# Overlap of the layer-1 tail with the first shared FFN tiles, extra TensorE warm-up matmuls, and a GpSimd share of the placement one-hots

A Trainium2 kernel in raw Bass, reviewed for correctness before it was run.

## The reference

~~~python
import numpy as np
import jax
import jax.numpy as jnp
def _softmax(x, axis=-1):
    return jax.nn.softmax(x, axis=axis)
def _gelu(x):
    return jax.nn.gelu(x, approximate=True)
def _silu(x):
    return jax.nn.silu(x)
def _sigmoid(x):
    return jax.nn.sigmoid(x)
def _layernorm(x, axis=-1, eps=1e-05):
    m = jnp.mean(x, axis=axis, keepdims=True)
    v = jnp.var(x, axis=axis, keepdims=True)
    return (x - m) / jnp.sqrt(v + eps)
def _scatter_add(tgt, idx, src, axis=0):
    return tgt.at[idx].add(src)
def _segment_sum(src, seg, n):
    return jax.ops.segment_sum(src, seg, n)
kernel_name = 'mk_xattn_ffn_d1_seqx_r8_3afa29'
def setup_inputs(seed: int=0):
    np.random.seed(seed)
    _w = jnp.asarray
    def _rec_inputs():
        import jax
        import jax.numpy as jnp
        _rk = jax.random.key(seed)
        x = -0.000125 + 0.9999 * jax.random.normal(jax.random.fold_in(_rk, 1), (4, 256, 256), jnp.float32)
        _lenS = 256 - jax.random.randint(jax.random.fold_in(_rk, 7), (4,), 0, max(1, 256 // 4) + 1, jnp.int32)
        _lenS2 = 256 - jax.random.randint(jax.random.fold_in(_rk, 8), (4,), 0, max(1, 256 // 4) + 1, jnp.int32)
        itok_BxS_13_99985 = jax.random.randint(jax.random.fold_in(_rk, 11), (4, 256), 13, 99986, jnp.int32)
        _ctx_2048P = jax.random.normal(jax.random.fold_in(_rk, 12), (4, 16, 256), jnp.float32)
        _ctx_2048c = jax.random.dirichlet(jax.random.fold_in(_rk, 512), 0.3 * jnp.ones((16,), jnp.float32), (4, 256))
        _ctx_2048t = jnp.einsum('bsk,bkd->bsd', _ctx_2048c, _ctx_2048P)
        _ctx_2048t = _ctx_2048t * jax.lax.rsqrt(jnp.mean(jnp.square(_ctx_2048t)) + 1e-12) * 0.953939
        ctx_2048 = 6.82029e-06 + 0.0200006 * (_ctx_2048t + 0.3 * jax.random.normal(jax.random.fold_in(_rk, 612), (4, 256, 256), jnp.float32))
        return (x, itok_BxS_13_99985, ctx_2048)
    x, itok_BxS_13_99985, ctx_2048 = _rec_inputs()
    def _L0_xattn_setup():
        import jax, jax.numpy as jnp
        import numpy as np
        B, S, D = (4, 512, 256)
        E = 4
        F = 1024 // E
        VOCAB = 12500
        key = jax.random.key(seed)
        k1, k2, k3, k4, k5 = jax.random.split(key, 5)
        hidden_states = jax.random.normal(k1, (B, S, D), dtype=jnp.float32)
        token_ids = jax.random.randint(k2, (B, S), 0, VOCAB, dtype=jnp.int64)
        Wg = jax.random.normal(k3, (E, F, D), dtype=jnp.float32) * 0.02
        Wu = jax.random.normal(k4, (E, F, D), dtype=jnp.float32) * 0.02
        Wd = jax.random.normal(k5, (E, D, F), dtype=jnp.float32) * 0.02
        return {'hidden_states': hidden_states, 'token_ids': token_ids, 'Wg': Wg, 'Wu': Wu, 'Wd': Wd}
    _L0_xattn_all = _L0_xattn_setup()
    _L0_xattn_in = {k: v for k, v in _L0_xattn_all.items() if k in ()}
    del _L0_xattn_all
    def _L0_ffn_setup():
        import jax, jax.numpy as jnp
        import numpy as np
        B, S, DIM = (2, 256, 256)
        E, K = (8, 2)
        H = DIM * 4 // 3
        key = jax.random.key(seed)
        ks = jax.random.split(key, 8)
        s = 0.02
        x = jax.random.normal(ks[0], (B, S, DIM), dtype=jnp.float32)
        sw1 = jax.random.normal(ks[1], (H, DIM), dtype=jnp.float32) * s
        sw2 = jax.random.normal(ks[2], (DIM, H), dtype=jnp.float32) * s
        sw3 = jax.random.normal(ks[3], (H, DIM), dtype=jnp.float32) * s
        ew1 = jax.random.normal(ks[4], (E, H, DIM), dtype=jnp.float32) * s
        ew2 = jax.random.normal(ks[5], (E, DIM, H), dtype=jnp.float32) * s
        ew3 = jax.random.normal(ks[6], (E, H, DIM), dtype=jnp.float32) * s
        wr = jax.random.normal(ks[7], (E, DIM), dtype=jnp.float32) * s
        return {'x': x, 'sw1': sw1, 'sw2': sw2, 'sw3': sw3, 'ew1': ew1, 'ew2': ew2, 'ew3': ew3, 'wr': wr}
    _L0_ffn_all = _L0_ffn_setup()
    _L0_ffn_in = {k: v for k, v in _L0_ffn_all.items() if k in ('sw1', 'sw2', 'sw3', 'ew1', 'ew2', 'ew3', 'wr')}
    del _L0_ffn_all
    return {'x': x, 'itok_BxS_13_99985': itok_BxS_13_99985, 'ctx_2048': ctx_2048, 'L0_ffn_sw1': _L0_ffn_in['sw1'], 'L0_ffn_sw2': _L0_ffn_in['sw2'], 'L0_ffn_sw3': _L0_ffn_in['sw3'], 'L0_ffn_ew1': _L0_ffn_in['ew1'], 'L0_ffn_ew2': _L0_ffn_in['ew2'], 'L0_ffn_ew3': _L0_ffn_in['ew3'], 'L0_ffn_wr': _L0_ffn_in['wr']}
def reference(x, itok_BxS_13_99985, ctx_2048, L0_ffn_sw1, L0_ffn_sw2, L0_ffn_sw3, L0_ffn_ew1, L0_ffn_ew2, L0_ffn_ew3, L0_ffn_wr):
    import jax
    import jax.numpy as jnp
    def _L0_xattn_ref(hidden_states, token_ids, Wg, Wu, Wd):
        import jax, jax.numpy as jnp
        import numpy as np
        B, S, D = (4, 512, 256)
        E = 4
        F = 1024 // E
        VOCAB = 12500
        tokens_per_expert = VOCAB // E
        tid = jnp.clip(token_ids, 0, VOCAB - 1)
        expert_ids = jnp.minimum(tid // tokens_per_expert, E - 1)
        out = jnp.zeros_like(hidden_states)
        for e in range(E):
            g = jax.nn.silu(jnp.einsum('bsd,fd->bsf', hidden_states, Wg[e]))
            u = jnp.einsum('bsd,fd->bsf', hidden_states, Wu[e])
            y = jnp.einsum('bsf,df->bsd', g * u, Wd[e])
            out = jnp.where((expert_ids == e)[..., None], y, out)
        return out
    def _L0_ffn_ref(x, sw1, sw2, sw3, ew1, ew2, ew3, wr):
        import jax, jax.numpy as jnp
        import numpy as np
        B, S, DIM = (2, 256, 256)
        E, K = (8, 2)
        H = DIM * 4 // 3
        shared = jax.nn.silu(x @ sw1.T) * (x @ sw3.T) @ sw2.T
        logits = x @ wr.T
        probs = jax.nn.softmax(logits, axis=-1)
        top_p, top_i = jax.lax.top_k(probs, K)
        top_p = top_p / jnp.sum(top_p, axis=-1, keepdims=True)
        gates = jnp.sum(jax.nn.one_hot(top_i, E, dtype=x.dtype) * top_p[..., None], axis=-2)
        u = jnp.einsum('bsd,ehd->bseh', x, ew1)
        v = jnp.einsum('bsd,ehd->bseh', x, ew3)
        h = jax.nn.silu(u) * v
        eo = jnp.einsum('bseh,edh->bsed', h, ew2)
        return shared + jnp.einsum('bsed,bse->bsd', eo, gates)
    x = x + _L0_xattn_ref(_layernorm(x, axis=-1), itok_BxS_13_99985, ctx_2048, ctx_2048, ctx_2048)
    x = x + _L0_ffn_ref(_layernorm(x, axis=-1), L0_ffn_sw1, L0_ffn_sw2, L0_ffn_sw3, L0_ffn_ew1, L0_ffn_ew2, L0_ffn_ew3, L0_ffn_wr)
    return x
_drawn_inputs = setup_inputs
def setup_inputs(seed=0):
    import zlib
    import numpy as np
    out = dict(_drawn_inputs(seed))
    spreads = {}
    factors = {'L0_ffn_ew1': 4.108,
     'L0_ffn_ew2': 4.084,
     'L0_ffn_ew3': 4.066,
     'L0_ffn_wr': 4.71,
     'L0_ffn_sw1': 3.857,
     'L0_ffn_sw2': 3.371,
     'L0_ffn_sw3': 3.369}
    for name, (base, spread) in spreads.items():
        noise = np.random.default_rng([zlib.crc32(name.encode()), seed]).standard_normal(out[name].shape)
        drawn = base * np.exp(spread * noise) if base else spread * noise
        out[name] = jnp.asarray(drawn.astype(out[name].dtype))
    for name, factor in factors.items():
        out[name] = (out[name] * factor).astype(out[name].dtype)
    return out
~~~

## The kernel before

This version passed the check below.

Parts that the change does not touch are left out, as marked.

~~~python
from collections import namedtuple
from contextlib import ExitStack
import concourse.bass as bass
from concourse import mybir
P = 128
T = 1024
D = 256
KD = D // P
TT = T // P
CE = 4
VOCAB = 12500
VSTEP = VOCAB // CE
E = 8
TOPK = 2
H = D * 4 // 3
HP = H + H % 2
NHC = -(-H // P)
HC = [min(c * P, H - P) for c in range(NHC)]
LAST = H - (NHC - 1) * P
RT = (TOPK * T + E * (P - 1)) // P
NT = TT + RT
WARM = (32, 16, 24)
NX = 3
EPS = 1e-5
U1 = 2 * HP
UNITS = KD + 1
UNIT_AT = [u * U1 for u in range(UNITS)] + [KD * U1 + NHC * D]
BIG = 3.0e38
fp32 = mybir.dt.float32
f32r = mybir.dt.float32r
bf16 = mybir.dt.bfloat16
i32 = mybir.dt.int32
u32 = mybir.dt.uint32
ALU = mybir.AluOpType
ACT = mybir.ActivationFunctionType
AX = mybir.AxisListType.X
Tile = namedtuple("Tile", "n p before")
def tile(g, c):
    return Tile(g * 2 + c, c % 2, g + c // 2)
def build(nc, x_d, ids_d, ctx_d, w13_d, w2_d, wr_d, out_d):
    es = ExitStack()
    with es:
        def sb(name, shape, dt=fp32):
            return es.enter_context(nc.sbuf_tensor(name, shape, dt))
        def sem(name):
            return es.enter_context(nc.semaphore(name))
        x2_dram = nc.dram_tensor("x2_rows", (T, D), fp32).ap()
        h2_dram = nc.dram_tensor("h2_rows", (T, D), fp32).ap()
# ... lines 49 to 77 left out
        N_CONST = 8
# ... lines 79 to 120 left out
        C = TOPK * TT
# ... lines 122 to 134 left out
        ps = es.enter_context(nc.psum_tensor("ps", [P, 8, 512], fp32))
# ... lines 136 to 158 left out
        s_C1, s_hhi1, s_hlo1 = sem("hid_transposed1"), sem("hidT_hi1"), sem("hidT_lo1")
        s_D1, s_acc1, s_x2 = sem("down1"), sem("x2_partial"), sem("x2_ready")
        s_st2, s_mv2, s_h2 = sem("stats2"), sem("mv2"), sem("h2_ready")
        s_E1, s_h2T, s_F1, s_lg = sem("h2_transposed"), sem("h2T_copied"), sem("logits"), sem("logits_copied")
# ... lines 163 to 169 left out
        s_C, s_hhi, s_hlo = sem("hid_transposed"), sem("hidT_hi_done"), sem("hidT_lo_done")
        s_D, s_y = sem("down_done"), sem("y_ready")
        s_init = [sem("sums_started0"), sem("sums_started1")]
        s_spare = sem("spare_rows_written")
        s_added = sem("sum_added")
        s_dv = sem("vector_routing_step")
        s_taken, s_rank, s_te = sem("taken"), sem("ranked"), sem("tile_experts")
        s_max8, s_at8 = sem("top8"), sem("top8_at")
        s_sm, s_exp = sem("softmax_shifted"), sem("softmax_exp")
        s_place1h, s_tokens, s_gates3 = sem("place_onehots"), sem("tokens_laid_out"), sem("gates_laid_out")
        s_inv, s_invg = sem("slot_tokens_summed"), sem("slot_gates_summed")
        s_slots = sem("slots_ready")
        block = es.enter_context(nc.Block())
        def unit(u, part_, e):
            return part_[0][:, e, u * U1:(u + 1) * U1] if u < KD else part_[1][:, e, :]
        def pipeline(eng, first, lo, hi, end, count, step):
            def peeled(i):
                def at(k):
                    n = i + k
                    return Tile(n, n % 2, n // 2) if 0 <= n < count else None
                step(at)
            for i in range(first, lo):
                peeled(i)
            if hi > lo:
                with eng.Fori(lo // 2, hi // 2) as g:
                    for c in (0, 1):
                        step(lambda k: tile(g, c + k))
            for i in range(hi, end):
                peeled(i)
        HI, LO = (w13_hi, w2_hi), (w13_lo, w2_lo)
        @block.sync
        def _(sp):
            def load_expert(e):
                for u in range(UNITS):
                    if e > 0:
                        sp.wait_ge(s_ulo, (e - 1) * UNITS + u + 1)
                    if u < KD:
                        to = stage[:, UNIT_AT[u]:UNIT_AT[u + 1]].rearrange("p (a h) -> p a h", a=2)
                        sp.dma_start(to[:, :, 0:H], w13_d[e, u * P:(u + 1) * P, :, :]).then_inc(s_unit[u], 16)
                    else:
                        to = stage[:, UNIT_AT[u]:UNIT_AT[u + 1]].rearrange("p (c d) -> p c d", c=NHC)
                        full = w2_d[e, 0:(NHC - 1) * P, :].rearrange("(c p) d -> p c d", p=P)
# ... lines 212 to 217 left out
            for e in range(CE):
                cols = slice(e * D, (e + 1) * D)
                sp.dma_start(raw[:, :, cols], ctx_d.rearrange("(k p) n -> p k n", p=P)[:, :, cols]).then_inc(s_ctx[e], 16)
            sp.dma_start(rows[:, 1, :], x_d[P:2 * P, :]).then_inc(s_x[1], 16)
            for n in range(NX):
                sp.dma_start(x2[:, n, :], x_d[bass.ts(n, P), :]).then_inc(s_xres[n], 16)
            sp.dma_start(wr_sb[:, :, :], wr_d.rearrange("(k p) e -> p k e", p=P)).then_inc(s_wr, 16)
            sp.dma_start(out_d[T:T + P, :], x_d[0:P, :]).then_inc(s_spare, 16)
            sp.wait_ge(s_ctxlo, CE)
            for e in range(E):
                load_expert(e)
            sp.wait_ge(s_n1, TT)
            for p in (0, 1):
                sp.wait_ge(s_h2st[p], 16)
                load_rows(Tile(p, p, 0))
            load_expert(E)
            def load_residual(j):
                sp.dma_start(x2[:, j.p, :], x2_dram[bass.ts(j.n, P), :]).then_inc(s_res[j.p], 16)
            def shared(at):
                if at(2):
                    sp.wait_ge(s_A, at(0).n + 1)
                    load_rows(at(2))
                if j := at(-2):
                    sp.wait_ge(s_y, j.n + 1)
                    sp.dma_start(out_d[bass.ts(j.n, P), :], y_sb[:, j.p, :]).then_inc(s_init[j.p], 16)
                    if at(0):
                        load_residual(at(0))
            for p in (0, 1):
                sp.wait_ge(s_h2st[p], 16 * (TT // 2))
            for b in range(NX):
                sp.wait_ge(s_x2st[b], 16 * len(range(b, TT, NX)))
            for p in (0, 1):
                load_residual(Tile(p, p, 0))
            pipeline(sp, 0, 2, TT - 2, TT + 2, TT, shared)
            sp.wait_ge(s_added, 16 * RT)
        @block.gpsimd
        def _(pool):
            pool.memset(ones[:, :], 1.0).then_inc(s_ones, 1)
            one = dict(allow_small_or_imprecise_dtypes=True)
            pool.iota(iota[:, :], [[1, P]], base=0, channel_multiplier=0, **one).then_inc(s_iota, 1)
            pool.iota(part[:, :], [[1, 1]], base=0, channel_multiplier=1, **one).then_inc(s_iota, 1)
            pool.memset(minus_half[:, :], -0.5).then_inc(s_const, 1)
            pool.memset(ones8[:, :], 1.0).then_inc(s_const, 1)
            pool.memset(taken[:, TT, :], 0.0).then_inc(s_const, 1)
            pool.iota(spare[:, :], [[1, 1]], base=T + P, channel_multiplier=1, **one).then_inc(s_const, 1)
            pool.iota(nspare[:, :], [[1, 1]], base=-(T + P), channel_multiplier=-1, **one).then_inc(s_const, 1)
            pool.iota(tile1[:, :], [[1, TT]], base=1, channel_multiplier=0, **one).then_inc(s_const, 1)
            pool.iota(k128[:, :, :], [[0, E], [P, TT]], base=0, channel_multiplier=0, **one).then_inc(s_const, 1)
            pool.memset(base[:, 0:1], 0.0).then_inc(s_const, 1)
            def low(n):
                e, u = divmod(n, UNITS)
                pool.wait_ge(s_uhi, n + 1)
                pool.tensor_tensor(unit(u, LO, e), stage[:, UNIT_AT[u]:UNIT_AT[u + 1]],
                                   unit(u, HI, e).bitcast(fp32), ALU.subtract).then_inc(s_ulo, 1)
            last_lows = {E: [E * UNITS], E + 1: range(E * UNITS + 1, (E + 1) * UNITS)}
            pool.wait_ge(s_const, 1)
            for i in range(-2, TT + 2):
                if i == 0:
                    pool.wait_ge(s_ctxlo, CE)
                    pads = stage[:, 0:KD * U1].rearrange("p (m h) -> p m h", h=HP)[:, :, H:HP]
                    pool.memset(pads, 0.0).then_inc(s_pad, 1)
                    pool.memset(stage[0:P - LAST, UNIT_AT[-1] - D:], 0.0).then_inc(s_pad, 1)
                cols = [c for c, n in ((0, i - 2), (1, i + 2)) if 0 <= n < TT]
                if 0 in cols:
                    pool.wait_ge(s_var2, i - 1)
                if 1 in cols:
                    pool.wait_ge(s_var1, i + 3)
                cut = slice(cols[0], cols[-1] + 1)
                pool.tensor_tensor(rstd[:, i % 2, cut], var[:, i % 2, cut], minus_half[:, 0:len(cols)],
                                   ALU.pow).then_inc(s_rs, 1)
                for n in range(i * UNITS, (i + 1) * UNITS) if 0 <= i < E else last_lows.get(i, ()):
                    low(n)
            pool.wait_ge(s_slots, 2)
            for r in range(-2, RT + 3):
                if r + 2 < RT:
                    n = r + 2
                    pool.wait_ge(s_A, n + TT - 1)
                    pool.indirect_dma_start(out=rows[:, n % 2, :], out_offset=None, in_=h2_dram,
                                            in_offset=bass.IndirectOffsetOnAxis(ap=src[:, n:n + 1], axis=0),
                                            ).then_inc(s_gath[n % 2], 16)
                if r - 3 >= 0:
                    n = r - 3
                    pool.wait_ge(s_y, n + TT + 1)
                    if n == 0:
                        pool.wait_ge(s_spare, 16)
                        for p in (0, 1):
                            pool.wait_ge(s_init[p], 16 * (TT // 2))
                    else:
                        pool.wait_ge(s_added, n * 16)
                    pool.indirect_dma_start(out=out_d, in_=y_sb[:, n % 2, :], in_offset=None,
                                            out_offset=bass.IndirectOffsetOnAxis(ap=dst[:, n:n + 1], axis=0),
                                            compute_op=ALU.add).then_inc(s_added, 16)
        @block.scalar
        def _(act):
            def load_x(t):
                act.dma_start(rows[:, t % 2, :], x_d[bass.ts(t, P), :]).then_inc(s_x[t % 2], 16)
            def high(n):
                e, u = divmod(n, UNITS)
                act.wait_ge(s_unit[u], (16 if u < KD else 32) * (e + 1))
                act.activation(unit(u, HI, e), stage[:, UNIT_AT[u]:UNIT_AT[u + 1]], ACT.Copy).then_inc(s_uhi, 1)
            act.dma_start(ids[:, :], ids_d).then_inc(s_ids, 16)
# ... lines 319 to 325 left out
            for e in range(CE // 2):
                ctx_high(e)
            def ffn(at):
                if j := at(0):
                    act.wait_ge(s_B, j.n + 1)
                    if not (isinstance(j.n, int) and j.n == 0):
                        act.wait_ge(s_hid, j.n)
                    act.activation(silu[:, :], ps_up[j.p][:, 0, 0:HP], ACT.Silu).then_inc(s_silu, 1)
                if j := at(1):
                    act.wait_ge(s_A, j.n + 1)
                    act.activation(inT_hi[:, j.p, :], ps_in[:, 0:D], ACT.Copy).then_inc(s_hi, 1)
                if j := at(-1):
                    act.wait_ge(s_C, j.n + 1)
                    act.activation(hidT_hi[:, j.p, :], ps_hid[:, 0:NHC * P], ACT.Copy).then_inc(s_hhi, 1)
            for i in range(-1, TT + 3):
                a, b, c, e = i + 1, i, i - 1, i - 3
                if 0 <= c < TT:
                    act.wait_ge(s_C1, c + 1)
                    act.activation(hidT_hi[:, c % 2, 0:D], ps_hid[:, 0:D], ACT.Copy).then_inc(s_hhi1, 1)
                if i == TT:
                    ffn(lambda k: Tile(0, 0, 0) if k == 1 else None)
                if 0 <= e < TT:
                    act.wait_ge(s_h2, e + 1)
                    act.dma_start(h2_dram[bass.ts(e, P), :], h2[:, e % 2, :]).then_inc(s_h2st[e % 2], 16)
                    act.dma_start(x2_dram[bass.ts(e, P), :], x2[:, e % NX, :]).then_inc(s_x2st[e % NX], 16)
                if NX <= b - 1 < TT:
                    act.wait_ge(s_x2st[(b - 1) % NX], 16 * ((b - 1) // NX))
                    act.dma_start(x2[:, (b - 1) % NX, :], x_d[bass.ts(b - 1, P), :]).then_inc(s_xres[(b - 1) % NX], 16)
                if 0 <= i - 1 <= E:
                    high(i * UNITS - 1)
# ... lines 356 to 375 left out
                    act.wait_ge(s_pad, 2)
                if 0 <= i <= E:
                    high(i * UNITS)
                if 0 <= b < TT:
                    act.wait_ge(s_pick, b + 1)
                    act.activation(silu[:, 0:D], picked[:, :], ACT.Silu).then_inc(s_silu1, 1)
                if 0 <= i <= E:
                    for u in range(1, UNITS - 1):
                        high(i * UNITS + u)
            pipeline(act, 0, 2, 2, 2, NT, ffn)
            act.wait_ge(s_sm, 1)
            act.activation(sm[:, :, :], sm[:, :, :], ACT.Exp).then_inc(s_exp, 1)
            act.activation(warm[:, :], part[:, :], ACT.Silu)
            pipeline(act, 2, 2, NT - 1, NT + 1, NT, ffn)
        @block.vector
        def _(dve):
            steps = [0]
            def link(ins):
                steps[0] += 1
                ins.then_inc(s_dv, 1)
                dve.wait_ge(s_dv, steps[0])
            def stats1(n):
# ... lines 398 to 404 left out
                dve.wait_ge(s_mv1, n + 1)
                dve.tensor_scalar(var[:, p, 1:2], mv[:, p, 1:2], EPS, None, ALU.add).then_inc(s_var1, 1)
                yield
            def stats_h2(n):
                p = n % 2
                dve.wait_ge(s_x2, n + 1)
                dve.bn_stats(stats2[:, p, :], x2[:, n % NX, :]).then_inc(s_st2, 1)
                yield
# ... lines 413 to 415 left out
                dve.wait_ge(s_mv2, n + 1)
                dve.tensor_scalar(var[:, p, 0:1], mv2[:, p, 1:2], EPS, None, ALU.add).then_inc(s_var2, 1)
                yield
            def norm1(n):
# ... lines 420 to 439 left out
            link(dve.tensor_scalar(ident[:, :], iota[:, :], part[:, 0:1], None, ALU.is_equal))
            dve.tensor_scalar(below[:, :], iota[:, :], part[:, 0:1], None, ALU.is_gt).then_inc(s_eye, 1)
            in_turn(stats1(0))
            dve.wait_ge(s_ids, 16)
# ... lines 444 to 461 left out
            def pick(out, src4, n, start, done_part, done):
                for e in range(start, CE):
                    at_ = src4[:, e // 2, (e % 2) * D:(e % 2 + 1) * D]
                    dve.scalar_tensor_tensor(out, at_, mine[:, n, e:e + 1], out, ALU.mult, ALU.add)\
                       .then_inc(done if e == CE - 1 else done_part, 1)
                    yield
                    if e < CE - 1:
                        dve.wait_ge(done_part, n * (CE - 1 - start) + e - start + 1)
            def down(n):
                dve.wait_ge(s_D1, n + 1)
                dve.wait_ge(s_xres[n % NX], 16 * (n // NX + 1))
                return pick(x2[:, n % NX, :], ps_y4, n, 0, s_x2p, s_x2)
            def ffn(at, shared=None):
                if j := at(1):
                    dve.wait_ge(s_hi, j.n + 1)
                    dve.tensor_tensor(inT_lo[:, j.p, :], ps_in[:, 0:D], inT_hi[:, j.p, :].bitcast(fp32),
                                      ALU.subtract).then_inc(s_lo, 1)
                if j := at(-1):
                    dve.wait_ge(s_hhi, j.n + 1)
                    dve.tensor_tensor(hidT_lo[:, j.p, :], ps_hid[:, 0:NHC * P], hidT_hi[:, j.p, :].bitcast(fp32),
                                      ALU.subtract).then_inc(s_hlo, 1)
                if j := at(0):
                    dve.wait_ge(s_silu, j.n + 1)
                    dve.tensor_tensor(hid[:, j.p, 0:HP], silu[:, :], ps_up[j.p][:, 1, 0:HP], ALU.mult).then_inc(s_hid, 1)
                if j := at(-2):
                    dve.wait_ge(s_D, j.n + 1)
                    if shared:
                        dve.wait_ge(s_res[j.p], 16 * (j.before + 1))
                        if j.n >= 2:
                            dve.wait_ge(s_init[j.p], 16 * j.before)
                        dve.tensor_tensor(y_sb[:, j.p, :], ps_y[:, 0:D], x2[:, j.p, :], ALU.add).then_inc(s_y, 1)
                    else:
                        r = j.n - TT
                        if isinstance(r, int) and r < 2:
                            dve.wait_ge(s_init[j.p], 16 * (TT // 2))
                        else:
                            dve.wait_ge(s_added, 16 * (r - 1))
                        dve.tensor_scalar(y_sb[:, j.p, :], ps_y[:, 0:D], sgate[:, bass.ds(r, 1)], None,
                                          ALU.mult).then_inc(s_y, 1)
            for i in range(-1, TT + 6):
                a, b, c, d, n = i + 1, i, i - 1, i - 2, i + 2
                if 0 <= i - 6 < TT:
                    dve.wait_ge(s_max8, i - 5)
                    dve.max_index(top8_at[:, i - 6, :], top8[:, i - 6, :], lg[:, i - 6, :]).then_inc(s_at8, 1)
                if 0 <= i - 5 < TT:
                    dve.wait_ge(s_lg, i - 4)
                    dve.max(top8[:, i - 5, :], lg[:, i - 5, :]).then_inc(s_max8, 1)
                if 0 <= c < TT:
                    dve.wait_ge(s_hhi1, c + 1)
                    dve.tensor_tensor(hidT_lo[:, c % 2, 0:D], ps_hid[:, 0:D], hidT_hi[:, c % 2, 0:D].bitcast(fp32),
                                      ALU.subtract).then_inc(s_hlo1, 1)
                if i == TT:
                    ffn(lambda k: Tile(0, 0, 0) if k == 1 else None)
                in_turn(down(d) if 0 <= d < TT else (), stats1(n) if 2 <= n < TT and i >= 0 else ())
                if 0 <= b < TT:
                    dve.wait_ge(s_pick0, b + 1)
                in_turn(pick(picked[:, :], ps_up[0], b, 1, s_pickp, s_pick) if 0 <= b < TT else (),
                        stats_h2(d) if 0 <= d < TT else ())
                if 0 <= a < TT:
                    dve.wait_ge(s_hi1, a + 1)
                    dve.tensor_tensor(inT_lo[:, a % 2, :], ps_in[:, 0:D], inT_hi[:, a % 2, :].bitcast(fp32),
                                      ALU.subtract).then_inc(s_lo1, 1)
                if i == -1:
                    for e in range(CE // 2, CE):
                        ctx_low(e)
                    in_turn(stats1(1))
                if 0 <= b < TT:
                    dve.wait_ge(s_silu1, b + 1)
                    dve.tensor_tensor(hid[:, b % 2, 0:D], silu[:, 0:D], picked[:, :], ALU.mult).then_inc(s_hid1, 1)
                if 0 <= d < TT:
                    norm_h2(d)
                if 0 <= n < TT:
                    norm1(n)
                if 0 <= i - 4 < TT:
                    dve.wait_ge(s_F1, i - 3)
                    dve.tensor_copy(lg[:, i - 4, :], ps_r[:, 0:E]).then_inc(s_lg, 1)
            def wide(x, shape):
                return x.to_broadcast(shape)
            def all_e(x):
                return x.unsqueeze(2).to_broadcast([P, TT, E])
            def over_t(x):
                return x.unsqueeze(1).to_broadcast([P, TT, E])
            def choose():
                dve.wait_ge(s_const, N_CONST)
                dve.wait_ge(s_at8, TT)
                link(dve.tensor_copy(chosen[:, :, :], top8_at[:, :, 0:TOPK].rearrange("p t k -> p k t")))
                link(dve.tensor_tensor(oh[:, :, :, :].rearrange("p k t e -> p (k t) e"),
                                       chosen[:, :, :].rearrange("p k t -> p (k t)").unsqueeze(2).to_broadcast([P, C, E]),
                                       iota[:, 0:E].unsqueeze(1).to_broadcast([P, C, E]), ALU.is_equal))
                dve.tensor_tensor(taken[:, 0:TT, :], oh[:, 0, :, :], oh[:, 1, :, :], ALU.add).then_inc(s_taken, 1)
                dve.tensor_tensor(sm[:, :, :], lg[:, :, :], top8[:, :, 0:1].to_broadcast([P, TT, E]),
                                  ALU.subtract).then_inc(s_sm, 1)
            def gates():
                dve.wait_ge(s_exp, 1)
                link(dve.tensor_reduce(ssum[:, :], sm[:, :, :], AX, ALU.add))
                link(dve.reciprocal(ssum[:, :], ssum[:, :]))
                link(dve.tensor_tensor(sm[:, :, :], sm[:, :, :], all_e(ssum[:, :]), ALU.mult))
            def gates2():
                for k in range(TOPK):
                    last = dve.tensor_tensor(tpx[:, k, :, :], sm[:, :, :], oh[:, k, :, :], ALU.mult)
# ... lines 562 to 564 left out
                link(dve.reciprocal(ssum[:, :], ssum[:, :]))
                link(dve.tensor_tensor(gate[:, :, :], tp[:, :, :], ssum[:, :].unsqueeze(1).to_broadcast([P, TOPK, TT]),
                                       ALU.mult))
            def bases():
                dve.wait_ge(s_rank, 1)
                count = ps_r[:, TT * E:(TT + 1) * E]
                link(dve.tensor_tensor(cmpk[:, :, :], count.unsqueeze(2).to_broadcast([P, E, TT]), k128[:, :, :],
                                       ALU.is_gt))
                link(dve.tensor_reduce(ntl[:, :], cmpk[:, :, :], AX, ALU.add))
                link(dve.tensor_tensor_scan(base[:, 1:E], ones8[:, 1:E], ntl[:, 0:E - 1], 0.0, ALU.mult, ALU.add))
            def places():
                rank = ps_r[:, 0:TT * E].rearrange("p (t e) -> p t e", t=TT)
                link(dve.scalar_tensor_tensor(slot_e[:, :, :], over_t(base[:, :]), float(P), rank, ALU.mult, ALU.add))
                link(dve.tensor_tensor(tpx[:, :, :, :], oh[:, :, :, :],
                                       slot_e[:, :, :].unsqueeze(1).to_broadcast([P, TOPK, TT, E]), ALU.mult))
                link(dve.tensor_reduce(pos[:, :, :], tpx[:, :, :, :], AX, ALU.add))
                link(dve.tensor_copy(posi[:, :], pos[:, :, :].rearrange("p k t -> p (k t)")))
                dve.tensor_scalar(loi[:, :], posi[:, :], P - 1, None, ALU.bitwise_and)
                link(dve.tensor_scalar(hii[:, :], posi[:, :], P.bit_length() - 1, None, ALU.logical_shift_right))
                dve.tensor_copy(lof[:, :], loi[:, :])
                link(dve.tensor_copy(hif[:, :], hii[:, :]))
            def place_onehots():
                dve.wait_ge(s_ulo, (E + 1) * UNITS)
                dve.tensor_tensor(place1h, lof[:, :].unsqueeze(2).to_broadcast([P, C, P]),
                                  iota[:, :].unsqueeze(1).to_broadcast([P, C, P]), ALU.is_equal).then_inc(s_place1h, 1)
            def token_lists():
                link(dve.tensor_tensor(tile1h, hif[:, :].unsqueeze(2).to_broadcast([P, C, RT]),
                                       iota[:, 0:RT].unsqueeze(1).to_broadcast([P, C, RT]), ALU.is_equal))
                for k in range(TOPK):
                    dve.tensor_tensor(tokens[:, k * TT:(k + 1) * TT, 0, :], tile1h[:, k * TT:(k + 1) * TT, :],
                                      tile1[:, :].unsqueeze(2).to_broadcast([P, TT, RT]), ALU.mult)
                dve.tensor_scalar(tokens[:, :, 1, :], tile1h, part[:, 0:1], None, ALU.mult).then_inc(s_tokens, 1)
            def tile_experts():
                link(dve.tensor_tensor(fend[:, :], base[:, :], ntl[:, :], ALU.add))
                link(dve.tensor_tensor(cmpj[:, :, :], fend[:, :].unsqueeze(1).to_broadcast([P, RT, E]),
                                       iota[:, 0:RT].unsqueeze(2).to_broadcast([P, RT, E]), ALU.is_le))
                link(dve.tensor_reduce(tef[:, :], cmpj[:, :, :], AX, ALU.add))
                dve.tensor_scalar(te[:, :], tef[:, :], float(E - 1), 1.0, ALU.min, ALU.add).then_inc(s_te, 1)
            def slots():
                dve.wait_ge(s_inv, 1)
                tile_of, place_of = inv_tok[:, 0, :], inv_tok[:, 1, :]
                dve.tensor_scalar(used[:, :], tile_of, 1.0, None, ALU.min)
                link(dve.tensor_scalar(tok[:, :], place_of, -float(P), None, ALU.add))
                link(dve.scalar_tensor_tensor(tok[:, :], tile_of, float(P), tok[:, :], ALU.mult, ALU.add))
                dve.tensor_scalar(src[:, :], tok[:, :], 0.0, None, ALU.max).then_inc(s_slots, 1)
                link(dve.tensor_scalar(off[:, :], used[:, :], nspare[:, 0:1], spare[:, 0:1], ALU.mult, ALU.add))
                dve.tensor_tensor(dst[:, :], tok[:, :], off[:, :], ALU.add).then_inc(s_slots, 1)
            def split_gates():
                g = gate[:, :, :].rearrange("p k t -> p (k t)")
                link(dve.tensor_copy(gpart[:, 0, :], g))
                link(dve.tensor_tensor(grest[:, 0, :], g, gpart[:, 0, :], ALU.subtract))
                link(dve.tensor_copy(gpart[:, 1, :], grest[:, 0, :]))
                link(dve.tensor_tensor(grest[:, 1, :], grest[:, 0, :], gpart[:, 1, :], ALU.subtract))
            def gate_lists():
                for v, of in enumerate((gpart[:, 0, :], gpart[:, 1, :], grest[:, 1, :])):
                    last = dve.tensor_tensor(gates3[:, :, v, :], tile1h, of.unsqueeze(2).to_broadcast([P, C, RT]),
                                             ALU.mult)
                last.then_inc(s_gates3, 1)
            def slot_gates():
                dve.wait_ge(s_invg, 1)
                link(dve.tensor_copy(sgate[:, :], inv_gate[:, 2, :]))
                link(dve.tensor_tensor(sgate[:, :], sgate[:, :], inv_gate[:, 1, :], ALU.add))
                link(dve.tensor_tensor(sgate[:, :], sgate[:, :], inv_gate[:, 0, :], ALU.add))
            choose()
            turns = {1: [bases, places], 2: [place_onehots], 3: [token_lists], 4: [slots, gates], 5: [tile_experts, gates2],
                     6: [split_gates, gate_lists], 8: [slot_gates]}
            for i in range(0, TT + 2):
                def at(k, i=i):
                    n = i + k
                    return Tile(n, n % 2, n // 2) if 0 <= n < NT else None
                ffn(at, shared=i - 2 < TT)
                for turn in turns.get(i, []):
                    turn()
            pipeline(dve, TT + 2, TT + 4, NT - 1, NT + 2, NT, ffn)
        @block.tensor
        def _(pe):
            def products(out, terms, done):
                n = len(terms) * 3
                q = 0
                for (ah, al), (bh, bl) in terms:
                    for a, b in ((ah, bh), (ah, bl), (al, bh)):
                        last = pe.matmul(out, a, b, start=q == 0, stop=q == n - 1)
                        q += 1
                if done is not None:
                    last.then_inc(done, 1)
            def transposes(out, of, starts, done):
# ... lines 651 to 653 left out
            def both(hi, lo, p, k):
                return hi[:, p, k * P:(k + 1) * P], lo[:, p, k * P:(k + 1) * P]
            def four(out, hi, lo, p, done, first=False):
                for b in range(2):
# ... lines 658 to 660 left out
                    terms = [(both(hi, lo, p, k), (ctx_hi[:, k, cols], ctx_lo[:, k, cols])) for k in range(KD)]
                    products(out[:, b, :], terms, done if b else None)
            def layer1(i):
                a, b, c, d, e, f = i + 1, i, i - 1, i - 1, i - 3, i - 4
                if 0 <= c < TT:
# ... lines 666 to 686 left out
                if 0 <= f < TT:
# ... lines 688 to 692 left out
                    for k in range(KD):
                        last = pe.matmul(ps_r[:, 0:E], h2T[:, k * P:(k + 1) * P], wr_sb[:, k, :], start=k == 0,
                                         stop=k == KD - 1)
                    last.then_inc(s_F1, 1)
                if i == TT:
                    pe.wait_ge(s_ulo, UNITS)
                    pe.wait_ge(s_pick, TT)
                    up(Tile(0, 0, 0))
                if 0 <= d < TT:
                    pe.wait_ge(s_hlo1, d + 1)
                    if d:
                        pe.wait_ge(s_x2, d)
                    four(ps_y4, hidT_hi, hidT_lo, d % 2, s_D1)
            def rank():
                pe.wait_ge(s_taken, 1)
                pe.wait_ge(s_lg, TT)
                out = ps_r[:, 0:(TT + 1) * E].rearrange("p (t e) -> p t e", e=E)
                pe.matmul(out, below[:, :], taken[:, :, :], start=True, stop=False)
                for t in range(TT):
                    n = TT - t
                    last = pe.matmul(out[:, t + 1:, :], ones[:, :],
                                     taken[:, t, :].unsqueeze(1).to_broadcast([P, n, E]),
                                     start=False, stop=t == TT - 1)
                last.then_inc(s_rank, 1)
            def invert(out, lists):
                for c in range(C):
                    last = pe.matmul(out, place1h[:, c, :], lists[:, c, :, :], start=c == 0, stop=c == C - 1)
                return last
            def invert_tokens():
                pe.wait_ge(s_place1h, 1)
                pe.wait_ge(s_tokens, 1)
                invert(inv_tok, tokens).then_inc(s_inv, 1)
            def invert_gates():
                pe.wait_ge(s_gates3, 1)
                invert(inv_gate, gates3).then_inc(s_invg, 1)
            def expert(j):
                if isinstance(j.n, int) and j.n < TT:
                    return 0
                return pe.value_load(te[0:1, bass.ds(j.n - TT, 1)], min_val=1, max_val=E)
            def rows_ready(j):
                if isinstance(j.n, int) and j.n < TT:
                    pe.wait_ge(s_rows[j.p], 16 * (j.before + 1))
                else:
                    pe.wait_ge(s_gath[j.p], 16 * (j.before - TT // 2 + 1))
            experts = {}
# ... lines 738 to 743 left out
            def up(j):
                pe.wait_ge(s_lo, j.n + 1)
                if j.n >= 2:
                    pe.wait_ge(s_hid, j.n - 1)
                e = experts[j.n]
                for half in range(2):
                    terms = [(both(inT_hi, inT_lo, j.p, k),
                              tuple(w[:, e, k * U1 + half * HP:k * U1 + (half + 1) * HP] for w in (w13_hi, w13_lo)))
                             for k in range(KD)]
                    products(ps_up[j.p][:, half, 0:HP], terms, s_B if half else None)
            def ffn(at):
                if j := at(1):
                    rows_in(j)
                if j := at(-1):
                    pe.wait_ge(s_hid, j.n + 1)
                    if not (isinstance(j.n, int) and j.n == 0):
                        pe.wait_ge(s_hlo, j.n)
                    transposes(ps_hid, hid[:, j.p, :], HC, s_C)
                if j := at(-2):
                    pe.wait_ge(s_hlo, j.n + 1)
                    if not (isinstance(j.n, int) and j.n == 0):
                        pe.wait_ge(s_y, j.n)
                    terms = [(both(hidT_hi, hidT_lo, j.p, c),
                              tuple(w[:, experts[j.n], c * D:(c + 1) * D] for w in (w2_hi, w2_lo))) for c in range(NHC)]
                    products(ps_y[:, 0:D], terms, s_D)
                if j := at(1):
                    up(j)
            def warm_up(n):
                for _ in range(n):
                    pe.matmul(ps_r[:, 0:P], ones[:, :], ones[:, :], start=True, stop=True)
            pe.wait_ge(s_ones, 1)
            warm_up(WARM[0])
            pe.wait_ge(s_eye, 1)
            for i in range(-1, TT + 4):
                if i in (0, 1):
                    warm_up(WARM[i + 1])
                layer1(i)
            turns = {1: rank, 4: invert_tokens, 7: invert_gates}
            for i in range(0, TT + 2):
                def at(k, i=i):
                    n = i + k
                    return Tile(n, n % 2, n // 2) if 0 <= n < NT else None
                if i == 0:
                    pe.wait_ge(s_x2, TT)
                if i in turns:
                    turns[i]()
                if i == TT - 1:
                    pe.wait_ge(s_te, 1)
                    pe.wait_ge(s_ulo, (E + 1) * UNITS)
                ffn(at)
            pipeline(pe, TT + 2, TT + 2, TT + 2, NT + 2, NT, ffn)
def kernel(x, itok_BxS_13_99985, ctx_2048, L0_ffn_sw1, L0_ffn_sw2, L0_ffn_sw3, L0_ffn_ew1, L0_ffn_ew2, L0_ffn_ew3,
           L0_ffn_wr):
    import concourse.bacc as bacc
    import numpy as np
    from concourse.bass_utils import run_bass_kernel_spmd
    def arr(a):
        return np.ascontiguousarray(np.asarray(a))
    x, ctx = arr(x), arr(ctx_2048)
    ids = arr(itok_BxS_13_99985)
    w1 = np.concatenate([arr(L0_ffn_sw1)[None], arr(L0_ffn_ew1)])
    w3 = np.concatenate([arr(L0_ffn_sw3)[None], arr(L0_ffn_ew3)])
    w2 = np.concatenate([arr(L0_ffn_sw2)[None], arr(L0_ffn_ew2)])
    arrays = {
        "x": x.reshape(T, D),
# ... lines 809 to 815 left out
    aps = [nc.dram_tensor("in_" + n, a.shape, mybir.dt.from_np(a.dtype), kind="ExternalInput").ap() for n, a in arrays.items()]
    out = nc.dram_tensor("out", (T + P, D), fp32, kind="ExternalOutput").ap()
    build(nc, *aps, out)
    r = run_bass_kernel_spmd(nc, [{"in_" + n: a for n, a in arrays.items()}], core_ids=[0])
    return r.results[0]["out"][:T].reshape(x.shape)
~~~

## The change

The change shortens the hand-over from the context-expert layer to the shared FFN. Tiles 0 and 1 of the FFN are interleaved with the last `layer1` trips on TensorE, ScalarE and VectorE, and two more warm-up bursts keep TensorE's clock up while it would otherwise idle. The routing turns move one trip later, and GpSimd builds half of `place1h` so that VectorE has less to do. The first two rows of normalised data are loaded before the last two experts, so that tile 0 can start earlier.

~~~diff
--- before.py
+++ after.py
@@ -18,9 +18,9 @@
 HC = [min(c * P, H - P) for c in range(NHC)]
 LAST = H - (NHC - 1) * P
 RT = (TOPK * T + E * (P - 1)) // P
 NT = TT + RT
-WARM = (32, 16, 24)
+WARM = {-1: 32, 0: 16, 1: 24, TT: 8, TT + 1: 16}
 NX = 3
 EPS = 1e-5
 U1 = 2 * HP
 UNITS = KD + 1
@@ -175,28 +175,31 @@
         s_dv = sem("vector_routing_step")
         s_taken, s_rank, s_te = sem("taken"), sem("ranked"), sem("tile_experts")
         s_max8, s_at8 = sem("top8"), sem("top8_at")
         s_sm, s_exp = sem("softmax_shifted"), sem("softmax_exp")
+        s_lof, s_place1h_first = sem("places_known"), sem("place_onehots_first")
         s_place1h, s_tokens, s_gates3 = sem("place_onehots"), sem("tokens_laid_out"), sem("gates_laid_out")
         s_inv, s_invg = sem("slot_tokens_summed"), sem("slot_gates_summed")
         s_slots = sem("slots_ready")
         block = es.enter_context(nc.Block())
         def unit(u, part_, e):
             return part_[0][:, e, u * U1:(u + 1) * U1] if u < KD else part_[1][:, e, :]
+        def peeled(i):
+            def at(k):
+                n = i + k
+                return Tile(n, n % 2, n // 2) if 0 <= n < NT else None
+            return at
         def pipeline(eng, first, lo, hi, end, count, step):
-            def peeled(i):
-                def at(k):
-                    n = i + k
-                    return Tile(n, n % 2, n // 2) if 0 <= n < count else None
-                step(at)
+            def alone(i):
+                step(lambda k: Tile(i + k, (i + k) % 2, (i + k) // 2) if 0 <= i + k < count else None)
             for i in range(first, lo):
-                peeled(i)
+                alone(i)
             if hi > lo:
                 with eng.Fori(lo // 2, hi // 2) as g:
                     for c in (0, 1):
                         step(lambda k: tile(g, c + k))
             for i in range(hi, end):
-                peeled(i)
+                alone(i)
         HI, LO = (w13_hi, w2_hi), (w13_lo, w2_lo)
         @block.sync
         def _(sp):
             def load_expert(e):
@@ -223,15 +226,16 @@
                 sp.dma_start(x2[:, n, :], x_d[bass.ts(n, P), :]).then_inc(s_xres[n], 16)
             sp.dma_start(wr_sb[:, :, :], wr_d.rearrange("(k p) e -> p k e", p=P)).then_inc(s_wr, 16)
             sp.dma_start(out_d[T:T + P, :], x_d[0:P, :]).then_inc(s_spare, 16)
             sp.wait_ge(s_ctxlo, CE)
-            for e in range(E):
+            for e in range(E - 1):
                 load_expert(e)
             sp.wait_ge(s_n1, TT)
             for p in (0, 1):
                 sp.wait_ge(s_h2st[p], 16)
                 load_rows(Tile(p, p, 0))
-            load_expert(E)
+            for e in range(E - 1, E + 1):
+                load_expert(e)
             def load_residual(j):
                 sp.dma_start(x2[:, j.p, :], x2_dram[bass.ts(j.n, P), :]).then_inc(s_res[j.p], 16)
             def shared(at):
                 if at(2):
@@ -286,8 +290,12 @@
                 pool.tensor_tensor(rstd[:, i % 2, cut], var[:, i % 2, cut], minus_half[:, 0:len(cols)],
                                    ALU.pow).then_inc(s_rs, 1)
                 for n in range(i * UNITS, (i + 1) * UNITS) if 0 <= i < E else last_lows.get(i, ()):
                     low(n)
+            pool.wait_ge(s_lof, 1)
+            for c in range(TT):
+                pool.tensor_scalar(place1h[:, c, :], iota[:, :], lof[:, c:c + 1], None,
+                                   ALU.is_equal).then_inc(s_place1h_first, 1)
             pool.wait_ge(s_slots, 2)
             for r in range(-2, RT + 3):
                 if r + 2 < RT:
                     n = r + 2
@@ -342,9 +350,11 @@
                 if 0 <= c < TT:
                     act.wait_ge(s_C1, c + 1)
                     act.activation(hidT_hi[:, c % 2, 0:D], ps_hid[:, 0:D], ACT.Copy).then_inc(s_hhi1, 1)
                 if i == TT:
-                    ffn(lambda k: Tile(0, 0, 0) if k == 1 else None)
+                    ffn(peeled(-1))
+                if i == TT + 1:
+                    ffn(peeled(0))
                 if 0 <= e < TT:
                     act.wait_ge(s_h2, e + 1)
                     act.dma_start(h2_dram[bass.ts(e, P), :], h2[:, e % 2, :]).then_inc(s_h2st[e % 2], 16)
                     act.dma_start(x2_dram[bass.ts(e, P), :], x2[:, e % NX, :]).then_inc(s_x2st[e % NX], 16)
@@ -381,9 +391,9 @@
                     act.activation(silu[:, 0:D], picked[:, :], ACT.Silu).then_inc(s_silu1, 1)
                 if 0 <= i <= E:
                     for u in range(1, UNITS - 1):
                         high(i * UNITS + u)
-            pipeline(act, 0, 2, 2, 2, NT, ffn)
+            ffn(peeled(1))
             act.wait_ge(s_sm, 1)
             act.activation(sm[:, :, :], sm[:, :, :], ACT.Exp).then_inc(s_exp, 1)
             act.activation(warm[:, :], part[:, :], ACT.Silu)
             pipeline(act, 2, 2, NT - 1, NT + 1, NT, ffn)
@@ -509,10 +519,10 @@
                 if 0 <= c < TT:
                     dve.wait_ge(s_hhi1, c + 1)
                     dve.tensor_tensor(hidT_lo[:, c % 2, 0:D], ps_hid[:, 0:D], hidT_hi[:, c % 2, 0:D].bitcast(fp32),
                                       ALU.subtract).then_inc(s_hlo1, 1)
-                if i == TT:
-                    ffn(lambda k: Tile(0, 0, 0) if k == 1 else None)
+                if i in (TT, TT + 1):
+                    ffn(peeled(i - TT - 1), shared=True)
                 in_turn(down(d) if 0 <= d < TT else (), stats1(n) if 2 <= n < TT and i >= 0 else ())
                 if 0 <= b < TT:
                     dve.wait_ge(s_pick0, b + 1)
                 in_turn(pick(picked[:, :], ps_up[0], b, 1, s_pickp, s_pick) if 0 <= b < TT else (),
@@ -531,8 +541,10 @@
                 if 0 <= d < TT:
                     norm_h2(d)
                 if 0 <= n < TT:
                     norm1(n)
+                if i == TT + 3:
+                    ffn(peeled(1), shared=True)
                 if 0 <= i - 4 < TT:
                     dve.wait_ge(s_F1, i - 3)
                     dve.tensor_copy(lg[:, i - 4, :], ps_r[:, 0:E]).then_inc(s_lg, 1)
             def wide(x, shape):
@@ -580,14 +592,15 @@
                 link(dve.tensor_reduce(pos[:, :, :], tpx[:, :, :, :], AX, ALU.add))
                 link(dve.tensor_copy(posi[:, :], pos[:, :, :].rearrange("p k t -> p (k t)")))
                 dve.tensor_scalar(loi[:, :], posi[:, :], P - 1, None, ALU.bitwise_and)
                 link(dve.tensor_scalar(hii[:, :], posi[:, :], P.bit_length() - 1, None, ALU.logical_shift_right))
-                dve.tensor_copy(lof[:, :], loi[:, :])
+                dve.tensor_copy(lof[:, :], loi[:, :]).then_inc(s_lof, 1)
+                dve.wait_ge(s_lof, 1)
                 link(dve.tensor_copy(hif[:, :], hii[:, :]))
             def place_onehots():
                 dve.wait_ge(s_ulo, (E + 1) * UNITS)
-                dve.tensor_tensor(place1h, lof[:, :].unsqueeze(2).to_broadcast([P, C, P]),
-                                  iota[:, :].unsqueeze(1).to_broadcast([P, C, P]), ALU.is_equal).then_inc(s_place1h, 1)
+                dve.tensor_tensor(place1h[:, TT:, :], lof[:, TT:].unsqueeze(2).to_broadcast([P, TT, P]),
+                                  iota[:, :].unsqueeze(1).to_broadcast([P, TT, P]), ALU.is_equal).then_inc(s_place1h, 1)
             def token_lists():
                 link(dve.tensor_tensor(tile1h, hif[:, :].unsqueeze(2).to_broadcast([P, C, RT]),
                                        iota[:, 0:RT].unsqueeze(1).to_broadcast([P, C, RT]), ALU.is_equal))
                 for k in range(TOPK):
@@ -625,15 +638,12 @@
                 link(dve.tensor_copy(sgate[:, :], inv_gate[:, 2, :]))
                 link(dve.tensor_tensor(sgate[:, :], sgate[:, :], inv_gate[:, 1, :], ALU.add))
                 link(dve.tensor_tensor(sgate[:, :], sgate[:, :], inv_gate[:, 0, :], ALU.add))
             choose()
-            turns = {1: [bases, places], 2: [place_onehots], 3: [token_lists], 4: [slots, gates], 5: [tile_experts, gates2],
-                     6: [split_gates, gate_lists], 8: [slot_gates]}
-            for i in range(0, TT + 2):
-                def at(k, i=i):
-                    n = i + k
-                    return Tile(n, n % 2, n // 2) if 0 <= n < NT else None
-                ffn(at, shared=i - 2 < TT)
+            turns = {2: [bases, places], 3: [place_onehots], 4: [token_lists], 5: [slots, gates], 6: [tile_experts, gates2],
+                     7: [split_gates, gate_lists], 9: [slot_gates]}
+            for i in range(2, TT + 2):
+                ffn(peeled(i), shared=i - 2 < TT)
                 for turn in turns.get(i, []):
                     turn()
             pipeline(dve, TT + 2, TT + 4, NT - 1, NT + 2, NT, ffn)
         @block.tensor
@@ -718,8 +728,9 @@
                 for c in range(C):
                     last = pe.matmul(out, place1h[:, c, :], lists[:, c, :, :], start=c == 0, stop=c == C - 1)
                 return last
             def invert_tokens():
+                pe.wait_ge(s_place1h_first, TT)
                 pe.wait_ge(s_place1h, 1)
                 pe.wait_ge(s_tokens, 1)
                 invert(inv_tok, tokens).then_inc(s_inv, 1)
             def invert_gates():
@@ -750,9 +761,9 @@
                     terms = [(both(inT_hi, inT_lo, j.p, k),
                               tuple(w[:, e, k * U1 + half * HP:k * U1 + (half + 1) * HP] for w in (w13_hi, w13_lo)))
                              for k in range(KD)]
                     products(ps_up[j.p][:, half, 0:HP], terms, s_B if half else None)
-            def ffn(at):
+            def ffn(at, before_up=None):
                 if j := at(1):
                     rows_in(j)
                 if j := at(-1):
                     pe.wait_ge(s_hid, j.n + 1)
@@ -765,33 +776,33 @@
                         pe.wait_ge(s_y, j.n)
                     terms = [(both(hidT_hi, hidT_lo, j.p, c),
                               tuple(w[:, experts[j.n], c * D:(c + 1) * D] for w in (w2_hi, w2_lo))) for c in range(NHC)]
                     products(ps_y[:, 0:D], terms, s_D)
+                if before_up is not None:
+                    before_up()
                 if j := at(1):
                     up(j)
             def warm_up(n):
                 for _ in range(n):
-                    pe.matmul(ps_r[:, 0:P], ones[:, :], ones[:, :], start=True, stop=True)
+                    pe.matmul(ps_r[:, 512 - P:], ones[:, :], ones[:, :], start=True, stop=True)
             pe.wait_ge(s_ones, 1)
-            warm_up(WARM[0])
+            warm_up(WARM[-1])
             pe.wait_ge(s_eye, 1)
-            for i in range(-1, TT + 4):
-                if i in (0, 1):
-                    warm_up(WARM[i + 1])
+            for i in range(-1, TT + 2):
+                if i >= 0:
+                    warm_up(WARM.get(i, 0))
                 layer1(i)
-            turns = {1: rank, 4: invert_tokens, 7: invert_gates}
-            for i in range(0, TT + 2):
-                def at(k, i=i):
-                    n = i + k
-                    return Tile(n, n % 2, n // 2) if 0 <= n < NT else None
-                if i == 0:
-                    pe.wait_ge(s_x2, TT)
+            ffn(peeled(0), before_up=lambda: pe.wait_ge(s_x2, TT))
+            layer1(TT + 2)
+            ffn(peeled(1), before_up=lambda: layer1(TT + 3))
+            turns = {2: rank, 5: invert_tokens, 8: invert_gates}
+            for i in range(2, TT + 2):
                 if i in turns:
                     turns[i]()
                 if i == TT - 1:
                     pe.wait_ge(s_te, 1)
                     pe.wait_ge(s_ulo, (E + 1) * UNITS)
-                ffn(at)
+                ffn(peeled(i))
             pipeline(pe, TT + 2, TT + 2, TT + 2, NT + 2, NT, ffn)
 def kernel(x, itok_BxS_13_99985, ctx_2048, L0_ffn_sw1, L0_ffn_sw2, L0_ffn_sw3, L0_ffn_ew1, L0_ffn_ew2, L0_ffn_ew3,
            L0_ffn_wr):
     import concourse.bacc as bacc
~~~

## The check

The check is the build for the chip, then a run in the instruction-level simulator with its race detector on. The run must end, and the outputs must be finite and agree with the reference within bounds. The ways it can end:

A. it passes
B. a data race: two accesses to the same memory (SBUF, PSUM or DRAM) that nothing orders, a PSUM bank conflict among them
C. a semaphore race: a wait that different increments can meet, or an increment or clear that is not ordered with a wait and can change what the wait sees
D. deadlock or hang: instructions wait on each other for ever, whether the build finds the cycle, the simulator stops, or the run times out
E. NaN or inf turns up in an output or on the way
F. wrong values: finite, but they differ from the reference by more than the check allows
G. a read of memory that was never written or still holds another tile's data, or an access out of bounds
H. the build refuses the kernel: no space, an operand or instruction that the hardware rules do not allow, or a check of the builder such as low-precision accumulation
I. the chip stops the program with an error

## The review, before the run

**Least trusted place: `warm_up` inside the logits window.** Warm-ups used to run only at i = -1, 0 and 1, while the first logits come at i = 4 (`f = i - 4`). Nobody read `ps_r` then. `WARM` now also holds `TT: 8, TT + 1: 16`, and the target moves to `ps_r[:, 512 - P:]`. The new columns 384–511 avoid the logits in columns 0–7, so no logit value is overwritten. `ps` is `[P, 8, 512]` fp32, though, so a 512-column slice is one 2 KiB bank and both ranges lie in it.

Order for i = 8:
- `layer1(7)` writes logits 3 and raises `s_F1` to 4. It then runs `four` for d = 6, which waits for `s_hlo1` >= 7 and `s_x2` >= 6.
- VectorE raises both early in its trip 7. Its `dve.tensor_copy(lg[:, i - 4, :], ps_r[:, 0:E])` for tile 3 is the last instruction of that trip, after `pick`, `hid` and `norm_h2`.
- TensorE goes straight from `four` into eight warm-up matmuls. No visible wait on `s_lg` >= 4 stands before them.

The same holds at i = 9. Logits 4 come from `layer1(8)`, and the later visible waits there (`s_ulo`, `s_pick`, `s_lo`, `s_hlo1` 8, `s_x2` 7) are met before the copy of tile 4 ends VectorE's trip 8. Sixteen warm-ups may then run against that copy.

So a TensorE write and a VectorE read of the same bank and partitions are unordered. The Trainium skill's page "PSUM — Partial Sum Buffer" says that such a pair collides even at disjoint columns, and that PSUM must be guarded by bank and quadrant. The visible uses of the other banks are separated by semaphores. A detector that works by bytes alone would accept this.

**Second doubt: `load_rows` before expert 7.** It now follows `s_n1` >= 8, `s_ulo` >= 18 and one `s_h2st` per slot. Before, it also followed `s_ulo` >= 21, which implied that tile 7 had been transposed. This is safe if `norm1` writes a separate buffer, as the choice of `s_n1` suggests. If `norm1` works in place, TensorE's transpose races the load. The body is not shown.

**GpSimd one-hots.**
- `lof` is ordered by `s_lof`, and `iota` reaches GpSimd through VectorE.
- `place1h` seems to lie over `stage`. The last `low` waited for `s_uhi` 27, so ScalarE's reads and the DMAs are done.
- There are eight increments of `s_place1h_first` against a wait for `TT` = 8. VectorE's half is `place1h[:, TT:, :]` with C = 16, so the two halves are disjoint and complete.
- `invert_gates` follows `invert_tokens` on TensorE.

**Deadlock, traced.**
- ScalarE at i = 9 waits for `s_B` 1 (`up` in `layer1(8)`) and `s_A` 2 (`ffn(peeled(0))` after `layer1(9)`). That trip needs only VectorE and ScalarE trips up to 8.
- VectorE at 9 needs `s_hi` 2 and `s_silu` 1, then runs `down(7)`, which meets `s_x2` 8 in `before_up`.
- `rows_in` of tile 2 needs the stores of ScalarE trip 10, and these do not need logits 7.
- VectorE at 11 gets `s_hi` 3, `s_hhi` 1 and `s_silu` 2 before TensorE's `up(2)` needs `s_lo` 3.
- Expert 7 is first needed at ScalarE trip 7; `s_n1` 8 comes from VectorE trip 5.
- Turns: rank 2, invert 5 and 8 on TensorE; 2 to 9 on VectorE. Each producer precedes its consumer, and `s_te` (trip 6) precedes the wait at 7.

**Reused buffers, safe.** `silu`, `hid`, `inT_*` and `hidT_*` for tiles 0–2 are written after `s_B`, `s_A` or `s_C`, which follow the layer-1 readers. `ps_up[1]` is kept behind `s_x2` 8.

**Accumulation bits and numerics.** The warm-up's `start=True` clears bits in the whole bank, but no group is open in `ps_r` then and data stay. The arithmetic is unchanged.

Chances: A 34%, B 52%, C 2%, D 4%, E 1%, F 2%, G 2%, H 2%, I 1%.

Forecast: B.

## The result

The version failed with a data race.

~~~text
PsumBankConflict: PSUM bank conflict (core 0): DVE READ(ps) and the earlier PE WRITE(ps) both use PSUM bank 7, partitions 0-31, and nothing orders them: the earlier instruction is PE instruction #308 and engine DVE is only synchronized with PE instructions through #288. Two engines may not access one 2048-byte PSUM bank within the same 32-partition quadrant at the same time, reads included and whether or not their bytes overlap (here partitions 0-127 on PE and 0-127 on DVE): the bank is one single-ported RAM per partition and the hardware does not arbitrate. On trn2 the NEFF runs to completion and NRT reports TRAINIUM_NC_ERROR_TYPE_PSUM_COLLISION (NRT_EXEC_COMPLETED_WITH_ERR, code 1004), a colliding read can return corrupted data and a colliding Activation or DVE write is mostly dropped; measured for every pairing of a PE write, an Activation read or write and a DVE read or write in one block, clean across quadrants and across banks. Order the two with a semaphore wait, or put them on different banks. (neuron-cc's scheduler fences such pairs, in a pass concourse does not run; Tile serializes the accesses to each PSUM bank.)
Prior Instruction I-1821 :  PE Matmult out=[dt.float32@ps_set+3968:[[4096, 128], [1, 128]]] in=[dt.bfloat16@ones_set:[[128, 128], [1, 128]], dt.bfloat16@ones_set:[[128, 128], [1, 128]]] start_tensor_calc=True stop_tensor_calc=True tile_size=(128, 128) tile_position=(0, 0) 
Current Instruction I-1100 : DVE TensorCopy wait:S[logits]>=4 out=[dt.float32@lg_set+24:[[64, 128], [1, 8]]] in=[dt.float32@ps_set+3584:[[4096, 128], [1, 8]]]  update:S[logits_copied]++1
~~~

## The repair

A later version passed the same check. Against the failing version:

~~~diff
--- before.py
+++ after.py
@@ -777,25 +777,27 @@
                     terms = [(both(hidT_hi, hidT_lo, j.p, c),
                               tuple(w[:, experts[j.n], c * D:(c + 1) * D] for w in (w2_hi, w2_lo))) for c in range(NHC)]
                     products(ps_y[:, 0:D], terms, s_D)
                 if before_up is not None:
                     before_up()
                 if j := at(1):
                     up(j)
             def warm_up(n):
                 for _ in range(n):
-                    pe.matmul(ps_r[:, 512 - P:], ones[:, :], ones[:, :], start=True, stop=True)
+                    pe.matmul(ps_hid[:, 0:P], ones[:, :], ones[:, :], start=True, stop=True)
             pe.wait_ge(s_ones, 1)
             warm_up(WARM[-1])
             pe.wait_ge(s_eye, 1)
             for i in range(-1, TT + 2):
-                if i >= 0:
-                    warm_up(WARM.get(i, 0))
+                if i >= 0 and i in WARM:
+                    if i >= 2:
+                        pe.wait_ge(s_hlo1, min(i - 1, TT))
+                    warm_up(WARM[i])
                 layer1(i)
             ffn(peeled(0), before_up=lambda: pe.wait_ge(s_x2, TT))
             layer1(TT + 2)
             ffn(peeled(1), before_up=lambda: layer1(TT + 3))
             turns = {2: rank, 5: invert_tokens, 8: invert_gates}
             for i in range(2, TT + 2):
                 if i in turns:
                     turns[i]()
                 if i == TT - 1:
~~~

## Which parts matter

Each of these was run through the same check:

- only the part of the repair at lines 786 to 786 (from `pe.matmul(ps_r[:, 512 - P:], ones[:, :], ones[:, :], start=True, stop=`) of the failing version: passed the check
- only the part of the repair at lines 791 to 792 (from `if i >= 0:`) of the failing version: failed with a data race, as before

## Why

The fault is the new schedule together with the target of `warm_up`. `WARM = {-1: 32, 0: 16, 1: 24, TT: 8, TT + 1: 16}` adds bursts at i = 8 and i = 9, and each matmul writes `ps_r[:, 512 - P:]`. VectorE still evacuates logits from that bank then, by `dve.tensor_copy(lg[:, i - 4, :], ps_r[:, 0:E])`. Columns 384–511 spare the logits' bytes but not the bank.

The message identifies both sides. The read starts at element 3584 = 7 × 512, and the write at 3968 = 3584 + 384, so both are in bank 7. The read goes to `lg_set+24` = 3 × 8 and waits for `logits>=4`, so it copies tile 3, in VectorE's trip i = 7.

The order of events:

1. TensorE in `layer1(7)` writes logits 3 (f = i - 4 = 3) and raises `s_F1` to 4.
2. The same trip runs `four` for d = 6, after `s_hlo1` >= 7 and `s_x2` >= 6. VectorE raises both in its trip 7 before it reaches the `lg` copy, which ends that trip.
3. TensorE enters i = 8 and issues eight warm-ups. No visible wait on `s_lg` precedes them.
4. VectorE's copy knows only that the logits matmul has finished.

The instruction numbers fit. `four` issues 2 halves × 2 values of k × 3 products = 12 matmuls, and 288 + 12 + 8 = 308. So #288 would be the last matmul of logits 3 and #308 the eighth warm-up. This assumes that waits take no number of their own, which the tool does not state, and that the lines of `four` left out issue nothing that is numbered.

By the same reading the sixteen warm-ups at i = 9 are unordered with the copy of tile 4. The run reported only one pair.

In the version before, warm-ups stood only before the loop and at i = 0 and 1, while logits begin at `layer1(4)`. No code shown reads the bank in that window.

**The repair.** The line that redirects the matmul to `ps_hid[:, 0:P]` passed alone and is the cure. It takes the warm-ups out of bank 7 and puts them where an existing wait already orders them. ScalarE reads `ps_hid` and raises `s_hhi1`; VectorE waits for that, reads `ps_hid` and raises `s_hlo1`. `four` in `layer1(7)` waits for `s_hlo1` >= 7 and in `layer1(8)` for >= 8, so both readers are finished before each of the two late bursts. This orders the accesses and does not merely silence the check.

The other change, `pe.wait_ge(s_hlo1, min(i - 1, TT))`, failed alone with the race as before. It waits for 7 at i = 8 and 8 at i = 9, values `four` has already awaited on TensorE. It adds no order, and `s_hlo1` says nothing of the later `lg` copy. It only states at the burst the order on which the new target relies. `if i >= 0 and i in WARM:` leaves the set of warm-ups unchanged.

Keeping `ps_r` and waiting for `s_lg` >= i - 4 before the late bursts should also order the pair, at the cost of a stall (not run).

The definitions of `ps_hid` and `ps_r`, and part of `layer1`, are not shown. That `ps_hid` lies outside bank 7 and is free of other conflicts rests on the passing run.

## On a chip

Yes, whenever a warm-up write and the copy overlap in time: the Trainium skill's "PSUM — Partial Sum Buffer" says that the hardware does not arbitrate a TensorE write against a VectorE read in one bank and quadrant, even at disjoint columns. The run then ends with status 1004 and the read can return wrong data, here logits that decide the routing. Whether the two overlap in a given run on the chip is not shown.

## The review in hindsight

The review was right. The deciding step was to reject disjoint columns as sufficient: "a 512-column slice is one 2 KiB bank and both ranges lie in it". It then compared what TensorE waits for with where VectorE's copy stands in its trip.

It named the pair the tool reported: the copy of tile 3 at the end of VectorE's trip 7 against "eight warm-up matmuls". It saw that `s_hlo1` and `s_x2` are raised early in that trip and so do not cover the copy. That is also why the repair's added wait failed alone.

Its second doubt, the earlier `load_rows`, was left conditional on a body not shown. The passing run with only the target line changed reports no race there.

## What to carry to other kernels

When filler matmuls are moved or added, list every read and write of their target bank by another engine over the new trips, and every accumulation group open in it; other columns of a bank give no protection against another engine's access. Check a proposed wait by finding where its increment stands in the other engine's program: one raised earlier in the trip than the read does not order the read. A bank whose last reader the issuing engine has already awaited is a candidate for the target, as in the one-line repair; check there too that its data are dead, that no accumulation group is open in it, and that every other engine's access to it is ordered.
